# A change to a kernel

A Trainium2 kernel in raw Bass. Each change is traced through the code before it is run; then its result is given, and at the end why.

## The inputs

From the reference program:

~~~python
kernel_name = 'mk_macaron_d2_jaxref_r8_976b86'
~~~

The reference program's inputs, by name, type and shape:

~~~text
L0_attn_x: float32 [2, 1024, 128]
L0_attn_Wi: float32 [256, 128]
L0_attn_bi: float32 [128]
L0_attn_Wf: float32 [256, 128]
L0_attn_bf: float32 [128]
L0_attn_Wg: float32 [256, 128]
L0_attn_bg: float32 [128]
L0_attn_Wo: float32 [256, 128]
L0_attn_bo: float32 [128]
L0_attn_Weg: float32 [128, 128]
L0_attn_beg: float32 [128]
L0_attn_gamma: float32 [128]
L0_attn_beta: float32 [128]
L0_ffn_Wqkv: float32 [6, 128, 3072]
L0_ffn_q_scale: float32 [6, 64]
L0_ffn_k_scale: float32 [6, 64]
L0_ffn_Wo: float32 [6, 1024, 128]
L0_ffn_ln_g: float32 [6, 128]
L0_ffn_ln_b: float32 [6, 128]
L0_ffn_W1: float32 [6, 128, 682]
L0_ffn_b1: float32 [6, 682]
L0_ffn_W2: float32 [6, 341, 128]
L0_ffn_b2: float32 [6, 128]
L1_attn_weight_qkv: float32 [128, 384]
L1_attn_out_w: float32 [128, 128]
L1_attn_out_b: float32 [128]
L1_ffn_wg1: float32 [128, 32]
L1_ffn_bg1: float32 [32]
L1_ffn_wg2: float32 [32, 40]
L1_ffn_bg2: float32 [40]
L1_ffn_We: float32 [20, 128, 128]
L1_ffn_be: float32 [20, 128]
~~~

## The kernel

This version passes the check below. Parts that the changes do not touch are left out, as marked.

~~~python
import itertools
from contextlib import ExitStack
import numpy as np
import concourse.bass as bass
from concourse import mybir
F32 = mybir.dt.float32
F16 = mybir.dt.float16
BF16 = mybir.dt.bfloat16
I32 = mybir.dt.int32
ALU = mybir.AluOpType
ACT = mybir.ActivationFunctionType
AX = mybir.AxisListType
P = 128
B, T = 2, 1024
NT = T // P
DEPTH, HEADS, DH, WIN = 6, 16, 64, 32
PAIRS = HEADS // 2
HALF = PAIRS // 2
NW = P // WIN
KEYS = 2 * WIN
INNER = HEADS * DH
FF = int(P * 4 * 2 / 3)
FFC = [(0, 128), (128, 128), (256, FF - 256)]
PAD = WIN + 1
# ... lines 25 to 29 left out
CUBIC = 0.6127962418008075, -2.0433132272690373, 1.8766156262487985
NEG = -1e30
LV = 9
EXPERTS, TOPK, GH = 20, 2, 32
def rope_tables():
    half = np.arange(0, DH, 2, dtype=np.float32)
# ... lines 36 to 41 left out
    scale = (base[None, :] ** power[:, None]).astype(np.float32)
    scale = np.concatenate([scale, scale], -1)
# ... lines 44 to 54 left out
def rsqrt_steps(dve, done, at, y, v, t, first, part=None):
# ... lines 56 to 61 left out
    scale, linear, constant = CUBIC
# ... lines 63 to 78 left out
def is_zero(t):
    return isinstance(t, int) and t == 0
def settle(eng, c):
    eng.sem_inc(c.settled, 1)
# ... lines 83 to 85 left out
        def _(sp):
            for sem in sems:
                sp.sem_inc(sem, 1)
class Chip:
    pass
def scope(nc, ctx):
    def sb(name, shape, dt=F32):
        return ctx.enter_context(nc.sbuf_tensor(name, shape, dt))
    def ps(name, shape, dt=F32):
        return ctx.enter_context(nc.psum_tensor(name, shape, dt))
    held = []
    def sem(name):
        if not held:
            ctx.callback(give_back)
        held.append(nc.alloc_semaphore(name=name))
        return held[-1]
    def give_back():
# ... lines 103 to 109 stand in the diff
        rows = sb("rows", [P, P])
# ... lines 111 to 116 stand in the diff
        c.col = {name: DEPTH * LV + i for i, name in enumerate(single)}
        with nc.Block() as block:
            @block.gpsimd
            def _(pool):
                pool.memset(c.ident[:, :], 0.0).then_inc(ident_done, 1)
                pool.memset(rows[:, :], 0.0).then_inc(cleared, 1)
                pool.wait_ge(ident_done, 1)
                pool.affine_select(out=c.ident[:, :], in_=c.ident[:, :], compare_op=ALU.not_equal, fill=1.0,
                                   base=0, pattern=[[-1, P]], channel_multiplier=1).then_inc(ident_done, 1)
                pool.wait_ge(ident_done, 2)
                settle(pool, c)
# ... lines 128 to 139 stand in the diff
                with nc.allow_non_contiguous_dma(reason="short vectors"):
# ... lines 141 to 148 stand in the diff
                act.wait_ge(mask_in, 16)
                act.copy(c.mask[:, :, :], maskf[:, :, :]).then_inc(copied, 1)
# ... lines 151 to 159 stand in the diff
                pe.wait_ge(x_in, 16 * B)
                for g in range(4):
                    for j in range(4):
                        last = pe.transpose(turned[g][:, j, :], xt[:, g * 4 + j, :], c.ident[:, :])
# ... lines 164 to 170 stand in the diff
        stats = sb(name + "stats", [P, NGR, 4, 6])
        mv = sb(name + "mv", [P, NGR, 4, 2])
# ... lines 173 to 189 stand in the diff
                    for j in range(4):
# ... lines 191 to 197 stand in the diff
            @block.vector
            def _(dve):
                for g in range(NGR):
                    dve.wait_ge(tok_ready, g + 1)
                    for j in range(4):
                        dve.bn_stats(stats[:, g, j, :], tok[g][:, j, :]).then_inc(stat, 1)
                for g in range(NGR):
                    dve.wait_ge(stat, 4 * (g + 1))
                    for j in range(4):
                        dve.bn_aggr(mv[:, g, j, :], stats[:, g, j, :]).then_inc(aggr, 1)
                dve.wait_ge(aggr, 4 * NGR)
                dve.tensor_copy(var[:, :], mv[:, :, :, 1].rearrange("p g j -> p (g j)")).then_inc(var_ready, 1)
# ... lines 210 to 221 stand in the diff
                        gain, offset = (c.cols[:, c.col[x]:c.col[x] + 1] for x in affine)
                        act.activation(dst[:, b, s:s + GT], back[g][:, :], ACT.Identity, bias=offset, scale=gain).then_inc(out_done, 1)
                    else:
                        act.copy(dst[:, b, s:s + GT], back[g][:, :]).then_inc(out_done, 1)
def residual_phase(nc, c, name, scale):
    with ExitStack() as ctx:
        _, _, sem = scope(nc, ctx)
        done = sem(name)
        with nc.Block() as block:
            @block.vector
            def _(dve):
                for b in range(B):
                    dve.scalar_tensor_tensor(out=c.X[:, b, PAD:PAD + T], in0=c.xA[:, b, PAD:PAD + T], scalar=scale, in1=c.X[:, b, PAD:PAD + T],
                                             op0=ALU.mult, op1=ALU.add).then_inc(done, 1)
QUADS = HEADS // 4
# ... lines 237 to 239 left out
SPAN = 4
# ... lines 241 to 245 left out
RING = NW + 1
# ... lines 247 to 254 left out
    stage = n // (2 * SPAN)
    return stage, stage % DEPTH, n % 2, SPAN * (stage // DEPTH % 2) + n // 2 % SPAN
def pair_place(g):
    stage, layer, _, t = place(2 * g)
# ... lines 259 to 287 left out
    last = (t + 1) * P - 1 + FIRST_SLOT
# ... lines 289 to 310 left out
        def sem(name):
            return new("m_" + name)
        self.weights_in, self.expand_in, self.tables_in, self.wvo_in = (
            [sem(f"{x}{i}") for i in range(2)] for x in ("weights_in", "expand_in", "tables_in", "wvo_in"))
        self.stage_in, self.wvo_saved = sem("stage_in"), sem("wvo_saved")
        self.k_saved, self.k_fetched, self.v_saved, self.v_fetched = (
            [sem(f"{x}{b}") for b in range(B)] for x in ("k_saved", "k_fetched", "v_saved", "v_fetched"))
        self.wv_turned, self.wv_ready, self.wvo_done, self.wvo_ready = (
            sem("wv_turned"), sem("wv_ready"), sem("wvo_done"), sem("wvo_ready"))
        self.cleared = sem("cleared")
# ... lines 321 to 327 left out
        self.summed = sem("summed")
# ... lines 329 to 351 left out
def tensor_program(pe, c, s):
    bank = c.bank
# ... lines 354 to 356 left out
    ge, sb = bank[:, 3072:3584], bank[:, 3584:4096]
# ... lines 358 to 395 left out
        stage = place(n)[0]
# ... lines 397 to 404 left out
        stage = place(n)[0]
# ... lines 406 to 439 left out
        for pair in range(half * HALF, (half + 1) * HALF):
# ... lines 441 to 450 left out
        stage = place(n)[0]
# ... lines 452 to 456 left out
        for hq in range(4):
# ... lines 458 to 465 left out
        for quad in range(QUADS):
# ... lines 467 to 472 left out
        _, _, b, t = place(n)
# ... lines 474 to 479 left out
        for quad in range(QUADS):
# ... lines 481 to 492 left out
    def turn_weights(stage, half):
        pe.wait_ge(s.stage_in, 32 * (stage + 1))
        if stage:
            pe.wait_ge(s.wvo_ready, 4 * stage)
        claim("vp", s.wv_ready, 2 * stage + half + 1)
        for k in range(HALF):
            pair = half * HALF + k
            last = pe.transpose(vp[:, k * P:(k + 1) * P], c.Wv[:, pair * P:(pair + 1) * P], c.ident[:, :])
        last.then_inc(s.wv_turned, 1)
    def join_weights(stage, hq):
        pe.wait_ge(s.wv_ready, 2 * stage + 2)
        claim("vp", s.wvo_ready, 4 * stage + hq + 1)
        par = hq % 2
        rows = slice(64 * par, 64 * par + 64)
        for quad in range(QUADS):
            pair = 2 * quad + hq // 2
            last = pe.matmul(vp[:, quad * P:(quad + 1) * P], c.WvT[rows, pair, :], c.Wo[rows, pair, :], start=True, stop=True)
        last.then_inc(s.wvo_done, 1)
    def make_weights(f, half):
        stage, quarter = divmod(f, SPAN)
# ... lines 513 to 518 left out
    def rows(g):
# ... lines 520 to 599 left out
    def gates(g):
        if not pair_ok(g):
            return
        stage = pair_place(g)[0]
        pe.wait_ge(s.expand_in[stage % 2], 48 * (stage // 2 + 1))
# ... lines 605 to 614 left out
        stage = pair_place(g)[0]
# ... lines 616 to 622 left out
    def contract(g):
        if not pair_ok(g):
            return
        stage = pair_place(g)[0]
        pe.wait_ge(s.f_prod, 3 * g + 3)
        claim("of", s.f_x, g + 1)
# ... lines 629 to 638 stand in the diff
    for f in range(LAST):
        i = 2 * f
# ... lines 641 to 712 left out
def vector_program(dve, c, s):
    bank = c.bank
# ... lines 715 to 719 left out
    def swapped(a):
# ... lines 721 to 760 left out
        stage, _, _, t = place(n)
# ... lines 762 to 856 left out
        _, _, b, t = place(n)
# ... lines 858 to 949 left out
        layer = pair_place(g)[1]
# ... lines 951 to 957 left out
    def finish(g):
        if not pair_ok(g):
            return
        _, layer, t = pair_place(g)
# ... lines 962 to 1039 left out
def scalar_program(act, c, s):
    bank = c.bank
    qk, vp, of, sc = bank[:, 0:1024], bank[:, 1024:1536], bank[:, 1536:2048], bank[:, 2048:3072]
    ge, sb = bank[:, 3072:3584], bank[:, 3584:4096]
# ... lines 1044 to 1092 left out
    def take_k(n, half):
# ... lines 1094 to 1104 left out
        for par in range(2):
            rows = slice(64 * par, 64 * par + 64)
# ... lines 1107 to 1117 left out
        _, _, b, t = place(n)
# ... lines 1119 to 1138 left out
    def take_weights(stage, half):
        act.wait_ge(s.wv_turned, 2 * stage + half + 1)
        if stage:
            act.wait_ge(s.wvo_done, 4 * stage)
        act.copy(c.WvT[:, half * HALF:(half + 1) * HALF, :], vp.rearrange("p (k m) -> p k m", m=P)).then_inc(s.wv_ready, 1)
    def keep_weights(stage, hq):
        act.wait_ge(s.wvo_done, 4 * stage + hq + 1)
        if stage >= 2:
            act.wait_ge(s.v_done, NW * 2 * SPAN * (stage - 1))
            act.wait_ge(s.wvo_saved, 16 * (stage - 1))
        act.copy(c.Wvo[stage % 2][:, hq, :], vp).then_inc(s.wvo_ready, 1)
    def keep_made(i, half):
        stage, quarter = divmod(i, SPAN)
# ... lines 1152 to 1157 left out
    def scale(g):
        if not pair_ok(g):
            return
        layer = pair_place(g)[1]
# ... lines 1162 to 1197 left out
    def take_y_back(i):
# ... lines 1199 to 1202 left out
        gain, offset = (c.cols[:, c.col[a]:c.col[a] + 1] for a in ("L0_attn_gamma", "L0_attn_beta"))
# ... lines 1204 to 1216 left out
    def take_y_rows(i):
# ... lines 1218 to 1224 left out
        act.copy(c.yrow[:, :], vp[:, 0:GCOLS]).then_inc(s.y_taken, 1)
    def take_b_back(i):
# ... lines 1227 to 1231 left out
        act.copy(c.xA[:, :, at:at + P], vp[:, 0:GCOLS].rearrange("p (b k) -> p b k", b=B)).then_inc(s.b_ready, 1)
    def gelu(g):
        if not pair_ok(g):
            return
        layer = pair_place(g)[1]
# ... lines 1237 to 1239 left out
        for i in (2, 0, 1):
            w = FFC[i][1]
            gate = (of[0:w, 0:GCOLS], of[0:w, GCOLS:], vp[0:w, 0:GCOLS])[i]
            k = layer * LV + 6 + i
            act.activation(c.fg[0:w, i, :], gate, ACT.Gelu, bias=c.cols[0:w, k:k + 1]).then_inc(s.f_gelu, 1)
        act.activation(c.scrap[:, :], c.ones[:, 0:1], ACT.Exp).then_inc(s.table_loaded, 1)
    beg = c.cols[:, c.col["L0_attn_beg"]:c.col["L0_attn_beg"] + 1]
    for vg in c.vg:
# ... lines 1248 to 1257 stand in the diff
        step_g.begin(f)
        step.begin(f)
# ... lines 1260 to 1339 left out
def pool_program(pool, c, s):
# ... lines 1341 to 1343 left out
    def shift(n):
        if not tile_ok(n):
            return
        stage, layer, b, t = place(n)
# ... lines 1348 to 1368 left out
    def move_k(n):
# ... lines 1370 to 1377 left out
        for par in range(2):
            rows = slice(64 * par, 64 * par + 64)
# ... lines 1380 to 1419 left out
    def shift_rows(g):
        if not pair_ok(g):
            return
        _, layer, t = pair_place(g)
# ... lines 1424 to 1430 left out
        if t == SPAN:
            pool.tensor_copy(c.fx[64:P, :, 1:], c.xB[64:P, :, at:at + P - 1]).then_inc(s.fx_ready, 1)
            pool.wait_ge(s.fx_ready, done + 2)
            pool.tensor_copy(c.fx[64:P, :, 0:1], c.fcol[64:P, layer, :].unsqueeze(2)).then_inc(s.fx_ready, 1)
# ... lines 1435 to 1437 left out
        if t == SPAN - 1:
            pool.tensor_copy(c.fcol[64:P, layer, :].unsqueeze(2), c.xB[64:P, :, at + P - 1:at + P]).then_inc(s.row_kept, 1)
            pool.wait_ge(s.row_kept, ROWS_KEPT[g])
    def add_h(f):
        for t in range(NT):
            if added_at(t) == f:
                at = PAD + t * P
                pool.wait_ge(s.h_ready, P * (t + 1))
                pool.tensor_tensor(c.xA[:, :, at:at + P], c.h[t % 2][:, :, :], c.xA[:, :, at:at + P], ALU.add).then_inc(s.y_added, 1)
    def add_y(f):
        g = f + 2
        if not from_recurrence(g):
            return
# ... lines 1451 to 1460 stand in the diff
    pool.memset(c.cn[:, :, :], 0.0).then_inc(s.zeroed, 1)
    pool.memset(c.h[1][:, :, :], 0.0).then_inc(s.zeroed, 1)
    pool.wait_ge(s.cleared, 8)
# ... lines 1464 to 1485 left out
def sync_program(sp, c, s):
    def halves(buf, at):
        return [buf[64 * par:64 * par + 64, :, par, at:at + WIN] for par in range(2)]
    def load_recurrence():
        sp.wait_ge(s.wvo_done, 4 * DEPTH)
# ... lines 1491 to 1512 left out
    def save_v(stage):
        if stage < 0 or stage // DEPTH % 2:
            return
        for n in (2 * SPAN * stage + 6, 2 * SPAN * stage + 7):
# ... lines 1517 to 1519 left out
            sp.dma_start(c.v_kept[stage % DEPTH, n % 2], c.Vw[n % 2][:, (NW * SPAN - 1) % RING, :]).then_inc(s.v_saved[n % 2], 16)
    def fetch_v(stage):
        if stage < 0 or stage // DEPTH % 2 == 0:
            return
        for n in (2 * SPAN * stage, 2 * SPAN * stage + 1):
            sp.wait_ge(s.pv_done, n - 1)
            sp.wait_ge(s.v_saved[n % 2], 16 * kept_of(n - 2))
            sp.dma_start(c.Vw[n % 2][:, (NW * SPAN - 1) % RING, :], c.v_kept[stage % DEPTH, n % 2]).then_inc(s.v_fetched[n % 2], 16)
    for stage in range(STAGES + 1):
        layer, first = stage % DEPTH, SPAN * (stage // DEPTH % 2)
        here = stage < STAGES
# ... lines 1531 to 1543 stand in the diff
            load_recurrence()
        save_k(stage - 2)
# ... lines 1546 to 1548 left out
        if here:
            if stage >= DEPTH:
                sp.wait_ge(s.v_done, NW * 2 * SPAN * (stage - 1))
                sp.wait_ge(s.wvo_saved, 16 * max(layer + 1, min(DEPTH, stage - 1)))
# ... lines 1553 to 1563 stand in the diff
    for i in range(2):
        sp.wait_ge(s.weights_in[i], 16 * (STAGES // 2))
        sp.wait_ge(s.tables_in[i], 16 * (STAGES // 2))
        sp.wait_ge(s.expand_in[i], 48 * (STAGES // 2))
        sp.wait_ge(s.wvo_in[i], 16 * (STAGES - DEPTH) // 2)
    sp.wait_ge(s.stage_in, 32 * DEPTH)
    for b in range(B):
        sp.wait_ge(s.k_saved[b], 16 * KEPT[-1])
# ... lines 1572 to 1620 stand in the diff
        c.ssq, c.floor, c.nv, c.rnorm, c.ntmp = (sb(x, [P, STATS]) for x in ("ssq", "floor", "nv", "rnorm", "ntmp"))
# ... lines 1622 to 1629 stand in the diff
        c.fx, c.fxnT = sb("fx", [P, GROUP, P]), sb("fxnT", [P, GCOLS])
        c.fxn, c.axn, c.yxn, c.bxn = (sb(x, [P, GROUP, P]) for x in ("fxn", "axn", "yxn", "bxn"))
# ... lines 1632 to 1636 left out
        c.Weg = sb("Weg", [P, P])
        c.h = [sb(f"h{i}", [P, B, P]) for i in range(2)]
# ... lines 1639 to 1645 stand in the diff
                sync_program(sp, c, s)
            @block.gpsimd
            def _(pool):
                pool.memset(c.xB[:, :, 0:PAD], 0.0).then_inc(s.cleared, 1)
                pool_program(pool, c, s)
            @block.tensor
            def _(pe):
                tensor_program(pe, c, s)
            @block.vector
            def _(dve):
                vector_program(dve, c, s)
            @block.scalar
            def _(act):
                scalar_program(act, c, s)
class Experts:
    pass
def experts_weights(nc, c, ctx):
    sb, _, sem = scope(nc, ctx)
# ... lines 1664 to 1668 left out
def load_experts(nc, c, x, sp):
    sp.dma_start(x.wg1[:, :], c.d["L1_ffn_wg1"]).then_inc(x.gate_in, 16)
    with nc.allow_non_contiguous_dma(reason="a short vector to a column"):
        sp.dma_start(x.bg1[:, :], c.d["L1_ffn_bg1"].rearrange("(p a) -> p a", a=1)).then_inc(x.small_in, 16)
    sp.dma_start(x.wg2[:, :], c.d["L1_ffn_wg2"]).then_inc(x.small_in, 16)
    sp.dma_start(x.bg2[:, :], c.d["L1_ffn_bg2"].partition_broadcast(P)).then_inc(x.small_in, 16)
    sp.dma_start(x.be[:, :], c.d["L1_ffn_be"]).then_inc(x.small_in, 16)
    sp.dma_start(x.We[:, :, :], c.d["L1_ffn_We"].rearrange("e p n -> p e n")).then_inc(x.w_in, 16)
def experts_phase(nc, c, nm, w):
    E, N16 = EXPERTS, B * NT
    EP = E + 8 - TOPK
    Z, BANKS = 4, E // 4
    with ExitStack() as ctx:
        sb, ps, sem = scope(nc, ctx)
        hT = sb("hT" + nm, [GH, B, T])
        lg, pb, gates = sb("lg" + nm, [P, N16, E]), sb("pb" + nm, [P, N16, EP]), sb("gates" + nm, [P, N16, EP])
# ... lines 1685 to 1687 left out
        xt = [sb(f"ext{b}" + nm, [P, P]) for b in range(B)]
        y = [[sb(f"ey{b}{i}" + nm, [P, P]) for i in range(2)] for b in range(B)]
        gates_now = [sb(f"gates_now{b}" + nm, [P, E]) for b in range(B)]
        z_ps, o_ps = ps("ez" + nm, [P, E * P]), ps("eo" + nm, [P, 512])
        l_ps, g_ps = ps("el" + nm, [P, 512]), ps("eg" + nm, [P, 512])
        h_ps = [z_ps[0:GH, g * 512:(g + 1) * 512] for g in range(4)]
        gt_ps = [(l_ps, g_ps)[g % 2][0:E, :] for g in range(4)]
# ... lines 1695 to 1702 stand in the diff
                def number(b, t):
                    return b, t, t * B + b
                body(*number(0, 0), None)
                body(*number(1, 0), number(0, 0))
                with eng.Fori(1, NT) as t:
                    body(*number(0, t), number(1, t - 1))
                    body(*number(1, t), number(0, t))
                last(*number(1, NT - 1))
            @block.gpsimd
# ... lines 1712 to 1733 stand in the diff
                for g in range(4):
                    pe.matmul(h_ps[g], w.wg1[:, :], c.xA[:, g // 2, PAD + (g % 2) * GT:PAD + (g % 2 + 1) * GT],
                              start=True, stop=True).then_inc(h_done, 1)
                pe.wait_ge(w.small_in, 16 * 4)
                for n in range(N16):
# ... lines 1739 to 1744 left out
                def turn_gates():
                    pe.wait_ge(topped, N16 + 1)
                    for g in range(4):
                        if g >= 2:
                            pe.wait_ge(gt_ready, g - 1)
                        for j in range(4):
                            last = pe.transpose(gt_ps[g][:, j * P:(j + 1) * P], gates[:, 4 * g + j, 0:E], c.ident[:, :])
# ... lines 1752 to 1771 stand in the diff
                act.wait_ge(w.small_in, 16 * 4)
                for g in range(4):
                    act.wait_ge(h_done, g + 1)
                    act.activation(hT[:, g // 2, (g % 2) * GT:(g % 2 + 1) * GT], h_ps[g], ACT.Gelu, bias=w.bg1[:, :]).then_inc(gelu, 1)
                act.wait_ge(soft, 3)
                act.activation(pb[:, :, 0:E], lg[:, :, :], ACT.Exp).then_inc(exped, 1)
                for g in range(4):
                    act.wait_ge(gt_turned, g + 1)
                    act.copy(gT[:, g // 2, (g % 2) * GT:(g % 2 + 1) * GT], gt_ps[g]).then_inc(gt_ready, 1)
            @block.vector
            def _(dve):
# ... lines 1783 to 1800 left out
                step(dve.tensor_tensor(pb[:, :, 0:E], pb[:, :, 0:E], wide(sm[:, :]), ALU.mult))
                for n in range(N16):
                    last = dve.max(top[:, n, :], pb[:, n, 0:E])
                step(last)
                step(dve.tensor_copy(drop[:, :, 0:TOPK], top[:, :, 0:TOPK]))
                for n in range(N16):
                    dve.match_replace(out=gates[:, n, :], in_to_replace=drop[:, n, :], in_values=pb[:, n, :],
# ... lines 1808 to 1824 stand in the diff
                            dve.tensor_scalar(acc, z, gate, None, ALU.mult).then_inc(y_done, 1)
# ... lines 1826 to 1831 stand in the diff
    with ExitStack() as ctx:
        sb, ps, sem = scope(nc, ctx)
# ... lines 1834 to 1836 left out
        V = sb("V", [P, B * NT, P])
# ... lines 1838 to 1842 left out
        bank = ps("a_banks", [P, 8 * 512])
        part = lambda i, n=1: bank[:, i * 512:(i + n) * 512]
        w_in, rounded, made, evacuated, turned_w = sem("fa_w_in"), sem("fa_rounded"), sem("fa_made"), sem("fa_evacuated"), sem("fa_turned_w")
        with nc.Block() as block:
            @block.sync
            def _(sp):
                sp.dma_start(w[:, :], c.d["L1_attn_weight_qkv"]).then_inc(w_in, 16)
                sp.dma_start(ow[:, :], c.d["L1_attn_out_w"]).then_inc(w_in, 16)
            @block.vector
            def _(dve):
# ... lines 1853 to 1857 left out
                for lo in (0, P - BAND):
                    rows = slice(lo, lo + BAND)
                    dve.tensor_copy(c.xA[rows, :, PAD:PAD + T], xh[rows, :, :]).then_inc(rounded, 1)
                    dve.tensor_copy(w[rows, :], wh[rows, :]).then_inc(rounded, 1)
# ... lines 1862 to 1879 left out
            def _(act):
                for what in range(2):
                    for g in range(4):
                        act.wait_ge(made, 4 * what + g + 1)
                        act.activation((qT, kT)[what][:, g // 2, (g % 2) * GT:(g % 2 + 1) * GT], part(4 * what + g), ACT.Copy,
                                       scale=(float(P) ** -0.5, 1.0)[what]).then_inc(evacuated, 1)
# ... lines 1886 to 1892 left out
        y_done, y_ready, o_done, added = sem("fa_y_done"), sem("fa_y_ready"), sem("fa_o_done"), sem("fa_added")
        start_at_one(nc, [scored, exped, pt_ready, y_ready, added, p_turned, y_done])
        s_ps, t_ps, y_ps, o_ps = [part(0, 2), part(2, 2)], part(4, 2), part(6), part(7)
        with nc.Block() as block:
# ... lines 1897 to 1904 left out
            def _(pool):
                with pool.Fori(0, NT) as t:
                    for b in range(B):
                        n = t * B + b
                        pool.wait_ge(scored, t * B + 1)
                        settle(pool, c)
                        pool.tensor_copy(qs[b][:, :], qT[:, b, bass.ds(t * P, P)]).then_inc(q_taken, 1)
            @block.tensor
            def _(pe):
# ... lines 1914 to 1933 left out
                def output(b, t, n):
                    pe.wait_ge(y_ready, n + 1 + 1)
                    pe.wait_ge(added, n + 1)
                    pe.matmul(o_ps[:, 0:P], owT[:, :], yT[b][:, :], start=True, stop=True).then_inc(o_done, 1)
# ... lines 1938 to 1949 left out
            def _(dve):
# ... lines 1951 to 1960 left out
                def add(b, t, n):
                    dve.wait_ge(o_done, n + 1)
                    at = t * P + PAD
                    bias = c.cols[:, c.col["L1_attn_out_b"]:c.col["L1_attn_out_b"] + 1]
                    dve.scalar_tensor_tensor(out=c.X[:, b, bass.ds(at, P)], in0=o_ps[:, 0:P], scalar=bias,
                                             in1=c.X[:, b, bass.ds(at, P)], op0=ALU.add, op1=ALU.add).then_inc(added, 1)
# ... lines 1967 to 2000 left out
def output_phase(nc, c, src, out):
    with ExitStack() as ctx:
        sb, ps, sem = scope(nc, ctx)
        turned = [ps(f"o_turned{i}", [P, 4, P]) for i in range(4)]
        ot = sb("ot", [P, B * NT, P])
        o_turned, o_copied, stored = sem("o_turned"), sem("o_copied"), sem("stored")
        with nc.Block() as block:
            @block.tensor
            def _(pe):
                for g in range(4):
                    for j in range(4):
                        b, t = g // 2, (g % 2) * 4 + j
                        last = pe.transpose(turned[g][:, j, :], src[:, b, PAD + t * P:PAD + (t + 1) * P], c.ident[:, :])
                    last.then_inc(o_turned, 1)
            @block.vector
            def _(dve):
                for g in range(4):
                    dve.wait_ge(o_turned, g + 1)
                    dve.tensor_copy(ot[:, 4 * g:4 * g + 4, :], turned[g][:, :, :]).then_inc(o_copied, 1)
            @block.sync
            def _(sp):
                for g in range(4):
                    b, t = g // 2, (g % 2) * 4
                    sp.wait_ge(o_copied, g + 1)
                    sp.dma_start(out[b, t * P:(t + 4) * P, :].rearrange("(t p) f -> p t f", p=P),
                                 ot[:, 4 * g:4 * g + 4, :]).then_inc(stored, 16)
                sp.wait_ge(stored, 16 * 4)
def program(nc, names, *aps):
    d = dict(zip(names, aps))
    out = aps[-1]
    with ExitStack() as ctx:
        sb, ps, sem = scope(nc, ctx)
# ... lines 2033 to 2035 left out
        stage = 5
        c.depth = DEPTH
        c.X, c.xA = (sb(x, [P, B, PAD + T]) for x in ("X", "xA"))
        c.ident, c.identb = sb("ident", [P, P]), sb("identb", [P, P], BF16)
# ... lines 2040 to 2042 left out
        c.tables = dram("tables", (DEPTH, P, 4, NT, DH))
        c.wvo_kept = dram("wvo_kept", (DEPTH, P, 4, QUADS * P))
        c.k_kept, c.v_kept = dram("k_kept", (DEPTH, B, P, PAIRS, WIN)), dram("v_kept", (DEPTH, B, P, QUADS * P))
# ... lines 2046 to 2058 stand in the diff
            full_attention_phase(nc, c)
        if stage >= 5:
            norm_phase(nc, c, "norm_h", c.X, c.xA)
            experts_phase(nc, c, "moe2", w)
        output_phase(nc, c, c.X, out)
_INS = ['L0_attn_x', 'L0_attn_Wi', 'L0_attn_bi', 'L0_attn_Wf', 'L0_attn_bf', 'L0_attn_Wg', 'L0_attn_bg', 'L0_attn_Wo',
        'L0_attn_bo', 'L0_attn_Weg', 'L0_attn_beg', 'L0_attn_gamma', 'L0_attn_beta', 'L0_ffn_Wqkv', 'L0_ffn_q_scale',
# ... lines 2066 to 2080 left out
~~~

## The check

Each version is built for the chip and then run in the instruction-level simulator with its race detector on. The run must end, and the outputs must be finite and agree with the reference within bounds. A version can fail by a data race, a semaphore race, a deadlock, NaN or inf, wrong values, a read of memory that it has not written, or a refusal by the build. The simulator fills memory that was never written with NaN and refuses most reads of bytes that still belong to an earlier tile.

## Change 1, to the kernel above

~~~diff
--- before.py
+++ after.py
@@ -103,7 +103,7 @@
         nc.clear_and_free_semaphores(held)
         nc.all_engine_barrier()
     return sb, ps, sem
-def load_phase(nc, c, d):
+def load_phase(nc, c, d, s, made, rope, qks, rope_in, stored):
     with ExitStack() as ctx:
         sb, ps, sem = scope(nc, ctx)
         xt = sb("xt", [P, B * NT, P])
@@ -111,6 +111,9 @@
         maskf = sb("maskf", [P, NT, KEYS])
         turned = [ps(f"ld_turned{i}", [P, 4, P]) for i in range(4)]
         turned_rows = ps("ld_turned_rows", [P, P])
+        turned_wv = [ps(f"ld_turned_wv{i}", [P, 512]) for i in range(2)]
+        joined = [turned[hq][:, :, :].rearrange("f t p -> f (t p)") for hq in range(4)]
+        x_copied, swapped, multiplied = sem("x_copied"), sem("tb_swapped"), sem("tb_multiplied")
         x_in, cleared, rows_in, mask_in = sem("x_in"), sem("ld_cleared"), sem("rows_in"), sem("mask_in")
         ident_done, x_turned, rows_turned, copied = sem("ident_done"), sem("x_turned"), sem("rows_turned"), sem("copied")
         single = ["L0_attn_bi", "L0_attn_bf", "L0_attn_bo", "L0_attn_bg", "L0_attn_beg", "L0_attn_gamma", "L0_attn_beta", "L1_attn_out_b"]
@@ -128,12 +131,18 @@
                 pool.tensor_copy(c.identb[:, :], c.ident[:, :]).then_inc(copied, 1)
                 pool.memset(c.xA[:, :, 0:PAD], 0.0).then_inc(cleared, 1)
                 pool.memset(c.ones[:, :], 1.0).then_inc(cleared, 1)
+                for buf in c.KT:
+                    pool.memset(buf[:, :, :, :], 0.0).then_inc(s.cleared, 1)
+                for buf in c.Vw:
+                    pool.memset(buf[:, :, :], 0.0).then_inc(s.cleared, 1)
             @block.sync
             def _(sp):
                 for b in range(B):
                     sp.dma_start(xt[:, b * NT:(b + 1) * NT, :],
                                  d["L0_attn_x"][b].rearrange("(t p) f -> p t f", p=P)).then_inc(x_in, 16)
                 sp.dma_start(maskf[:, :, :], d["mask"]).then_inc(mask_in, 16)
+                first_loads(sp, c, s, rope, qks, rope_in)
+                store_tables(sp, c, made, multiplied, stored)
             @block.scalar
             def _(act):
                 act.wait_ge(cleared, 1)
@@ -141,8 +150,8 @@
                     layered = [("L0_ffn_ln_g", 0, 0, P), ("L0_ffn_ln_b", 1, 0, P), ("L0_ffn_b2", 2, 0, P)]
                     layered += [("L0_ffn_b1", 3 + i, s, w) for i, (s, w) in enumerate(FFC)]
                     layered += [("L0_ffn_b1", 6 + i, FF + s, w) for i, (s, w) in enumerate(FFC)]
-                    for name, row, s, w in layered:
-                        act.dma_start(rows[row:DEPTH * LV:LV, 0:w], d[name][:, s:s + w]).then_inc(rows_in, 16)
+                    for name, row, lo, w in layered:
+                        act.dma_start(rows[row:DEPTH * LV:LV, 0:w], d[name][:, lo:lo + w]).then_inc(rows_in, 16)
                     for name in single:
                         act.dma_start(rows[c.col[name]:c.col[name] + 1, :],
                                       d[name].rearrange("(a f) -> a f", a=1)).then_inc(rows_in, 16)
@@ -151,9 +160,15 @@
                 act.wait_ge(x_turned, 4)
                 for g in range(4):
                     b, t = g // 2, (g % 2) * 4
-                    act.copy(c.X[:, b, PAD + t * P:PAD + (t + 4) * P], turned[g][:, :, :].rearrange("f t p -> f (t p)")).then_inc(copied, 1)
+                    act.copy(c.X[:, b, PAD + t * P:PAD + (t + 4) * P], turned[g][:, :, :].rearrange("f t p -> f (t p)")).then_inc(x_copied, 1)
+                for half in range(2):
+                    act.wait_ge(s.wv_turned, half + 1)
+                    act.copy(c.WvT[:, half * HALF:(half + 1) * HALF, :], turned_wv[half][:, :].rearrange("p (k m) -> p k m", m=P)).then_inc(s.wv_ready, 1)
                 act.wait_ge(rows_turned, 1)
                 act.copy(c.cols[:, :], turned_rows[:, :]).then_inc(copied, 1)
+                for hq in range(4):
+                    act.wait_ge(s.wvo_done, hq + 1)
+                    act.copy(c.Wvo[0][:, hq, :], joined[hq]).then_inc(s.wvo_ready, 1)
             @block.tensor
             def _(pe):
                 pe.wait_ge(ident_done, 2)
@@ -164,7 +179,32 @@
                     last.then_inc(x_turned, 1)
                 pe.wait_ge(rows_in, 16 * (9 + len(single)))
                 pe.transpose(turned_rows[:, :], rows[:, :], c.ident[:, :]).then_inc(rows_turned, 1)
-def norm_phase(nc, c, name, src, dst, affine=None, loads=None):
+                pe.wait_ge(s.stage_in, 32)
+                for half in range(2):
+                    for k in range(HALF):
+                        pair = half * HALF + k
+                        last = pe.transpose(turned_wv[half][:, k * P:(k + 1) * P], c.Wv[:, pair * P:(pair + 1) * P], c.ident[:, :])
+                    last.then_inc(s.wv_turned, 1)
+                pe.wait_ge(s.wv_ready, 2)
+                for hq in range(4):
+                    pe.wait_ge(x_copied, hq + 1)
+                    rows_of = slice(64 * (hq % 2), 64 * (hq % 2) + 64)
+                    for quad in range(QUADS):
+                        pair = 2 * quad + hq // 2
+                        last = pe.matmul(joined[hq][:, quad * P:(quad + 1) * P], c.WvT[rows_of, pair, :], c.Wo[rows_of, pair, :], start=True, stop=True)
+                    last.then_inc(s.wvo_done, 1)
+            @block.vector
+            def _(dve):
+                dve.wait_ge(rope_in, 16 * 3)
+                for i in range(2):
+                    halves = [qks[:, j, :].rearrange("p (l a d) -> p l a d", a=2, d=DH // 2) for j in (i, 2 + i)]
+                    for a in range(2):
+                        dve.tensor_copy(halves[1][:, :, a, :], halves[0][:, :, 1 - a, :]).then_inc(swapped, 1)
+                dve.wait_ge(swapped, 4)
+                for layer in range(DEPTH):
+                    for i in range(4):
+                        scaled_table(dve, made, rope, qks, layer, i).then_inc(multiplied, 1)
+def norm_phase(nc, c, name, src, dst, affine=None, beside=None):
     NGR = B * NG
     with ExitStack() as ctx:
         sb, ps, sem = scope(nc, ctx)
@@ -173,17 +213,17 @@
         var = sb(name + "var", [P, NGR * 4])
         rstd = sb(name + "rstd", [P, NGR * 4])
         tmp = sb(name + "tmp", [P, NGR * 4])
+        offset_of = sb(name + "offset", [P, NGR * 4])
         xn = sb(name + "xn", [P, NGR, 4, P])
         tok = [ps(f"{name}tok{g}", [P, 4, P]) for g in range(NGR)]
         back = [ps(f"{name}back{g}", [P, 4 * P]) for g in range(NGR)]
         tok_ready, stat, aggr, var_ready, newton = sem(name + "tok_ready"), sem(name + "stat"), sem(name + "aggr"), sem(name + "var_ready"), sem(name + "newton")
         xn_ready, back_ready, out_done = sem(name + "xn_ready"), sem(name + "back_ready"), sem(name + "out_done")
+        offset_ready, xn_scaled = sem(name + "offset_ready"), sem(name + "xn_scaled")
         place = [(g // NG, PAD + (g % NG) * GT) for g in range(NGR)]
         with nc.Block() as block:
-            if loads:
-                @block.sync
-                def _(sp):
-                    loads(sp)
+            if beside:
+                block.sync(beside)
             @block.tensor
             def _(pe):
                 for g, (b, s) in enumerate(place):
@@ -191,7 +231,8 @@
                         last = pe.transpose(tok[g][:, j, :], src[:, b, s + j * P:s + (j + 1) * P], c.ident[:, :])
                     last.then_inc(tok_ready, 1)
                 for g in range(NGR):
-                    pe.wait_ge(xn_ready, 4 * (g + 1))
+                    pe.wait_ge(xn_ready, 2 * (g + 1))
+                    pe.wait_ge(xn_scaled, 2 * (g + 1))
                     for j in range(4):
                         last = pe.transpose(back[g][:, j * P:(j + 1) * P], xn[:, g, j, :], c.ident[:, :])
                     last.then_inc(back_ready, 1)
@@ -210,12 +251,20 @@
                 dve.wait_ge(var_ready, 1)
                 rsqrt_steps(dve, newton, 0, rstd[:, :], var[:, :], tmp[:, :],
                             lambda: dve.tensor_scalar(var[:, :], var[:, :], 1e-5, 0.0, ALU.add, ALU.max))
+                dve.scalar_tensor_tensor(out=offset_of[:, :], in0=mv[:, :, :, 0].rearrange("p g j -> p (g j)"), scalar=-1.0, in1=rstd[:, :],
+                                         op0=ALU.mult, op1=ALU.mult).then_inc(offset_ready, 1)
                 for g in range(NGR):
-                    for j in range(4):
+                    for j in range(2):
                         dve.tensor_scalar(xn[:, g, j, :], tok[g][:, j, :], mv[:, g, j, 0:1],
                                           rstd[:, g * 4 + j:g * 4 + j + 1], ALU.subtract, ALU.mult).then_inc(xn_ready, 1)
             @block.scalar
             def _(act):
+                act.wait_ge(offset_ready, 1)
+                for g in range(NGR):
+                    for j in range(2, 4):
+                        k = g * 4 + j
+                        act.activation(xn[:, g, j, :], tok[g][:, j, :], ACT.Identity, bias=offset_of[:, k:k + 1],
+                                       scale=rstd[:, k:k + 1]).then_inc(xn_scaled, 1)
                 for g, (b, s) in enumerate(place):
                     act.wait_ge(back_ready, g + 1)
                     if affine:
@@ -629,10 +678,6 @@
         for i, (at, w) in enumerate(FFC):
             last = pe.matmul(of[:, GCOLS:], c.W2[stage % 2][0:w, i, :], c.fg[0:w, i, :], start=(i == 0), stop=(i == 2))
         last.then_inc(s.f_out, 1)
-    for half in range(2):
-        turn_weights(0, half)
-    for hq in range(4):
-        join_weights(0, hq)
     pe.matmul(ge, c.identb[:, :], c.mask[:, :, :].rearrange("p t k -> p (t k)"), start=True, stop=True)
     pe.matmul(sb, c.identb[:, :], c.mask[:, :, :].rearrange("p t k -> p (t k)"), start=True, stop=True).then_inc(s.opened, 1)
     step = Steps(recur)
@@ -1248,10 +1293,6 @@
         for b in range(B):
             act.activation(vg[:, :].rearrange("p (k c) -> p c k", k=P)[:, B + b, :], c.ones[:, :], ACT.Identity, bias=beg, scale=0.0).then_inc(s.offset_in, 1)
     act.wait_ge(s.offset_in, 2 * B)
-    for half in range(2):
-        take_weights(0, half)
-    for hq in range(4):
-        keep_weights(0, hq)
     step_g, step = Steps(recur_g), Steps(recur)
     for f in range(LAST):
         i = 2 * f
@@ -1451,10 +1492,6 @@
         at = PAD + pair_place(g)[2] * P
         pool.wait_ge(s.y_ready, TAKEN[g])
         pool.tensor_tensor(c.X[:, :, at:at + P], c.X[:, :, at:at + P], c.yl[:, :].rearrange("p (b k) -> p b k", b=B), ALU.add).then_inc(s.y_in_x, 1)
-    for buf in c.KT:
-        pool.memset(buf[:, :, :, :], 0.0).then_inc(s.cleared, 1)
-    for buf in c.Vw:
-        pool.memset(buf[:, :, :], 0.0).then_inc(s.cleared, 1)
     pool.memset(c.ssq[:, :], 1.0).then_inc(s.cleared, 1)
     pool.memset(c.floor[:, 0:2 * HEADS], 0.0).then_inc(s.cleared, 1)
     pool.memset(c.floor[:, 2 * HEADS:], 1e-5).then_inc(s.cleared, 1)
@@ -1531,13 +1568,13 @@
         if here:
             if stage >= 2:
                 sp.wait_ge(s.k_done, 4 * SPAN * (stage - 1))
-            sp.dma_start(c.Wqk[stage % 2][:, :], c.d["L0_ffn_Wqkv"][layer, :, 0:2 * INNER]).then_inc(s.weights_in[stage % 2], 16)
+            if stage:
+                sp.dma_start(c.Wqk[stage % 2][:, :], c.d["L0_ffn_Wqkv"][layer, :, 0:2 * INNER]).then_inc(s.weights_in[stage % 2], 16)
             if stage >= 2:
                 sp.wait_ge(s.k_prod, 4 * SPAN * (stage - 1))
             sp.dma_start(c.rl[stage % 2][:, :, :].rearrange("p i (t d) -> p i t d", d=DH), c.tables[layer, :, :, first:first + SPAN, :]).then_inc(s.tables_in[stage % 2], 16)
-        if stage < DEPTH:
-            if stage:
-                sp.wait_ge(s.wvo_done, 4 * stage)
+        if 0 < stage < DEPTH:
+            sp.wait_ge(s.wvo_done, 4 * stage)
             sp.dma_start(c.Wv[:, :], c.d["L0_ffn_Wqkv"][layer, :, 2 * INNER:]).then_inc(s.stage_in, 16)
             sp.dma_start(c.Wo[:, :, :], c.d["L0_ffn_Wo"][layer].rearrange("(j p) n -> p j n", p=P)).then_inc(s.stage_in, 16)
         if stage == DEPTH:
@@ -1553,11 +1590,8 @@
                 sp.dma_start(c.Wvo[stage % 2][:, :, :], c.wvo_kept[layer]).then_inc(s.wvo_in[stage % 2], 16)
             if stage >= 2:
                 sp.wait_ge(s.f_out, SPAN * (stage - 1))
-            w1, w2 = c.W1[stage % 2], c.W2[stage % 2]
-            w = FFC[2][1]
-            sp.dma_start(w1[:, :], c.d["L0_ffn_W1"][layer]).then_inc(s.expand_in[stage % 2], 16)
-            sp.dma_start(w2[:, 0:2, :], c.d["L0_ffn_W2"][layer, 0:256, :].rearrange("(j p) n -> p j n", p=P)).then_inc(s.expand_in[stage % 2], 16)
-            sp.dma_start(w2[0:w, 2, :], c.d["L0_ffn_W2"][layer, 256:FF, :]).then_inc(s.expand_in[stage % 2], 16)
+            if stage:
+                expand_in(sp, c, s, stage)
         if stage < DEPTH:
             sp.wait_ge(s.wvo_ready, 4 * (stage + 1))
             sp.dma_start(c.wvo_kept[layer], c.Wvo[stage % 2][:, :, :]).then_inc(s.wvo_saved, 16)
@@ -1572,49 +1606,46 @@
         sp.wait_ge(s.k_fetched[b], 16 * FETCHED[-1])
         sp.wait_ge(s.v_saved[b], 8 * KEPT[-1])
         sp.wait_ge(s.v_fetched[b], 8 * FETCHED[-1])
-def tables_phase(nc, c, d):
-    with ExitStack() as ctx:
-        sb, ps, sem = scope(nc, ctx)
-        rope, qks = sb("rope", [P, 4, NT, DH]), sb("qks", [P, 4, DEPTH * DH])
-        made = [sb(f"tables{i}", [P, 4, NT, DH]) for i in range(DEPTH)]
-        rope_in, swapped, multiplied, stored = sem("rope_in"), sem("tb_swapped"), sem("tb_multiplied"), sem("tb_stored")
-        with nc.Block() as block:
-            @block.sync
-            def _(sp):
-                sp.dma_start(rope[:, :, :, :], d["rope"]).then_inc(rope_in, 16)
-                sp.dma_start(qks[:, 0, :], d["L0_ffn_q_scale"].rearrange("l f -> (l f)").partition_broadcast(P)).then_inc(rope_in, 16)
-                sp.dma_start(qks[:, 1, :], d["L0_ffn_k_scale"].rearrange("l f -> (l f)").partition_broadcast(P)).then_inc(rope_in, 16)
-                for layer in range(DEPTH):
-                    sp.wait_ge(multiplied, 4 * (layer + 1))
-                    sp.dma_start(c.tables[layer], made[layer][:, :, :, :]).then_inc(stored, 16)
-                sp.wait_ge(stored, 16 * DEPTH)
-            @block.vector
-            def _(dve):
-                dve.wait_ge(rope_in, 16 * 3)
-                for i in range(2):
-                    halves = [qks[:, j, :].rearrange("p (l a d) -> p l a d", a=2, d=DH // 2) for j in (i, 2 + i)]
-                    for a in range(2):
-                        dve.tensor_copy(halves[1][:, :, a, :], halves[0][:, :, 1 - a, :]).then_inc(swapped, 1)
-                dve.wait_ge(swapped, 4)
-                for layer in range(DEPTH):
-                    for i in range(4):
-                        scale = qks[:, 2 * (i % 2) + i // 2, layer * DH:(layer + 1) * DH]
-                        dve.tensor_tensor(made[layer][:, i, :, :], rope[:, i, :, :], scale.unsqueeze(1).to_broadcast([P, NT, DH]),
-                                          ALU.mult).then_inc(multiplied, 1)
-def main_phase(nc, c):
+def weight_buffers(c, sb):
+    c.Wqk = [sb(f"Wqk{i}", [P, 2 * INNER]) for i in range(2)]
+    c.Wvo = [sb(f"Wvo{i}", [P, 4, QUADS * P]) for i in range(2)]
+    lent = [sb(f"lent{i}", [P, INNER]) for i in range(3)]
+    c.Wv, c.Wo, c.WvT = lent[0], *(a[:, :].rearrange("p (j n) -> p j n", n=P) for a in lent[1:])
+    c.Wg = lent[0][:, :].rearrange("p (g a n) -> p g a n", g=4, a=2)
+    c.W1 = [sb(f"W1{i}", [P, 2 * FF]) for i in range(2)]
+    c.W2 = [sb(f"W2{i}", [P, 3, P]) for i in range(2)]
+    c.KT = [sb(f"KT{i}", [P, PAIRS, 2, WIN + P]) for i in range(2)]
+    c.Vw = [sb(f"Vw{i}", [P, RING, QUADS * P]) for i in range(2)]
+def expand_in(sp, c, s, stage):
+    layer = stage % DEPTH
+    w1, w2 = c.W1[stage % 2], c.W2[stage % 2]
+    w = FFC[2][1]
+    sp.dma_start(w1[:, :], c.d["L0_ffn_W1"][layer]).then_inc(s.expand_in[stage % 2], 16)
+    sp.dma_start(w2[:, 0:2, :], c.d["L0_ffn_W2"][layer, 0:256, :].rearrange("(j p) n -> p j n", p=P)).then_inc(s.expand_in[stage % 2], 16)
+    sp.dma_start(w2[0:w, 2, :], c.d["L0_ffn_W2"][layer, 256:FF, :]).then_inc(s.expand_in[stage % 2], 16)
+def first_loads(sp, c, s, rope, qks, rope_in):
+    d = c.d
+    sp.dma_start(rope[:, :, :, :], d["rope"]).then_inc(rope_in, 16)
+    sp.dma_start(qks[:, 0, :], d["L0_ffn_q_scale"].rearrange("l f -> (l f)").partition_broadcast(P)).then_inc(rope_in, 16)
+    sp.dma_start(qks[:, 1, :], d["L0_ffn_k_scale"].rearrange("l f -> (l f)").partition_broadcast(P)).then_inc(rope_in, 16)
+    sp.dma_start(c.Wv[:, :], d["L0_ffn_Wqkv"][0, :, 2 * INNER:]).then_inc(s.stage_in, 16)
+    sp.dma_start(c.Wo[:, :, :], d["L0_ffn_Wo"][0].rearrange("(j p) n -> p j n", p=P)).then_inc(s.stage_in, 16)
+    sp.dma_start(c.Wqk[0][:, :], d["L0_ffn_Wqkv"][0, :, 0:2 * INNER]).then_inc(s.weights_in[0], 16)
+    expand_in(sp, c, s, 0)
+def scaled_table(eng, made, rope, qks, layer, i):
+    scale = qks[:, 2 * (i % 2) + i // 2, layer * DH:(layer + 1) * DH]
+    return eng.tensor_tensor(made[layer][:, i, :, :], rope[:, i, :, :], scale.unsqueeze(1).to_broadcast([P, NT, DH]), ALU.mult)
+def store_tables(sp, c, made, multiplied, stored):
+    for layer in range(DEPTH):
+        sp.wait_ge(multiplied, 4 * (layer + 1))
+        sp.dma_start(c.tables[layer], made[layer][:, :, :, :]).then_inc(stored, 16)
+def main_phase(nc, c, s):
     with ExitStack() as ctx:
         sb, ps, sem = scope(nc, ctx)
         c.xB = sb("xB", [P, B, PAD + SPAN * P])
         c.xcol, c.fcol = sb("xcol", [P, DEPTH, B]), sb("fcol", [P, DEPTH, B])
         c.rl = [sb(f"rl{i}", [P, 4, SPAN * DH]) for i in range(2)]
-        c.Wqk = [sb(f"Wqk{i}", [P, 2 * INNER]) for i in range(2)]
-        c.Wvo = [sb(f"Wvo{i}", [P, 4, QUADS * P]) for i in range(2)]
-        lent = [sb(f"lent{i}", [P, INNER]) for i in range(3)]
-        c.Wv, c.Wo, c.WvT = lent[0], *(a[:, :].rearrange("p (j n) -> p j n", n=P) for a in lent[1:])
-        c.Wg = lent[0][:, :].rearrange("p (g a n) -> p g a n", g=4, a=2)
         c.vg, c.vs = ([sb(f"{x}{i}", [P, n * P]) for i in range(2)] for x, n in (("vg", 2 * B), ("vs", 3 * B)))
-        c.W1 = [sb(f"W1{i}", [P, 2 * FF]) for i in range(2)]
-        c.W2 = [sb(f"W2{i}", [P, 3, P]) for i in range(2)]
         c.xq = [sb(f"xq{i}", [P, P]) for i in range(4)]
         c.t1 = [sb(f"t1{i}", [P, 2 * INNER]) for i in range(2)]
         c.t2, c.sq = sb("t2", [P, INNER]), sb("sq", [P, 2 * INNER])
@@ -1622,8 +1653,6 @@
         c.mx = sb("mx", [P, HEADS])
         c.rsum, c.rinv = ([sb(f"{x}{i}", [P, HEADS]) for i in range(2)] for x in ("rsum", "rinv"))
         c.QT = sb("QT", [P, PAIRS, P])
-        c.KT = [sb(f"KT{i}", [P, PAIRS, 2, WIN + P]) for i in range(2)]
-        c.Vw = [sb(f"Vw{i}", [P, RING, QUADS * P]) for i in range(2)]
         c.probs = [sb(f"probs{i}", [P, QUADS, 2, 4, WIN]) for i in range(2)]
         c.PT = sb("PT", [P, 2, QUADS * P])
         c.at = sb("at", [P, P])
@@ -1639,7 +1668,6 @@
         c.ge, c.es, c.oc = sb("ge", [P, 2, B]), sb("es", [P, 3 * B]), sb("oc", [P, B])
         c.cn, c.fcn = sb("cn", [P, 2, B]), sb("fcn", [P, 2, B])
         c.bank = ps("banks", [P, 8 * 512])
-        s = MainSemaphores(sem)
         with nc.Block() as block:
             @block.sync
             def _(sp):
@@ -1695,8 +1723,8 @@
         h_done, gelu, logits = (sem(nm + x) for x in ("h_done", "gelu", "logits"))
         soft, exped, topped = (sem(nm + x) for x in ("soft", "exped", "topped"))
         gt_turned, gt_ready, filled = sem(nm + "gt_turned"), sem(nm + "gt_ready"), sem(nm + "filled")
-        x_taken, z_done, gates_taken, y_done, summed, turned, added = (
-            sem(nm + x) for x in ("x_taken", "z_done", "gates_taken", "y_done", "summed", "turned", "added"))
+        x_taken, z_done, gates_taken, y_done, turned, added = (
+            sem(nm + x) for x in ("x_taken", "z_done", "gates_taken", "y_done", "turned", "added"))
         start_at_one(nc, [added] + 2 * BANKS * [z_done] + E * [y_done])
         with nc.Block() as block:
             def tiles(eng, body, last):
@@ -1712,22 +1740,11 @@
             def _(pool):
                 pool.memset(pb[:, :, E:EP], -1.0).then_inc(filled, 1)
                 pool.memset(drop[:, :, TOPK:8], -1.0).then_inc(filled, 1)
-                def total(b, t, n):
-                    pool.wait_ge(y_done, (n + 1) * E + E)
-                    pool.tensor_tensor(y[b][0][:, :], y[b][0][:, :], y[b][1][:, :], ALU.add).then_inc(summed, 1)
                 def body(b, t, n, before):
                     pool.wait_ge(z_done, BANKS * n + BANKS)
                     settle(pool, c)
                     pool.tensor_copy(xt[b][:, :], c.xA[:, b, bass.ds(PAD + t * P, P)]).then_inc(x_taken, 1)
-                    if is_zero(t):
-                        pool.wait_ge(topped, N16 + 1)
-                    else:
-                        pool.wait_ge(y_done, n * E)
-                    pool.tensor_copy(gates_now[b][:, :],
-                                     gates[:, bass.ds(b * NT + t, 1), 0:E].rearrange("p n e -> p (n e)")).then_inc(gates_taken, 1)
-                    if before:
-                        total(*before)
-                tiles(pool, body, total)
+                tiles(pool, body, lambda b, t, n: None)
             @block.tensor
             def _(pe):
                 pe.wait_ge(w.gate_in, 16)
@@ -1752,20 +1769,23 @@
                         last.then_inc(gt_turned, 1)
                     pe.wait_ge(gt_ready, 4)
                 def output(b, t, n):
-                    pe.wait_ge(summed, n + 1)
+                    pe.wait_ge(y_done, (n + 1) * E + E)
                     pe.wait_ge(added, n + 1)
-                    pe.matmul(o_ps[:, 0:P], y[b][0][:, :], c.ident[:, :], start=True, stop=False)
+                    for i in range(2):
+                        pe.matmul(o_ps[:, 0:P], y[b][i][:, :], c.ident[:, :], start=(i == 0), stop=False)
                     pe.matmul(o_ps[:, 0:P], w.be[:, :], gT[:, b, bass.ds(t * P, P)], start=False, stop=True).then_inc(turned, 1)
                 def body(b, t, n, before):
                     pe.wait_ge(x_taken, n + 1)
                     for i in range(BANKS):
                         if i == 2 and before:
-                            if is_zero(t):
-                                turn_gates()
-                            output(*before)
+                            if not is_zero(t):
+                                output(*before)
                         pe.wait_ge(y_done, n * E + Z * (i + 1))
                         pe.matmul(z_ps[:, i * 512:(i + 1) * 512], xt[b][:, :],
                                   w.We[:, Z * i:Z * i + Z, :].rearrange("p e n -> p (e n)"), start=True, stop=True).then_inc(z_done, 1)
+                    if is_zero(t) and before:
+                        turn_gates()
+                        output(*before)
                 tiles(pe, body, output)
             @block.scalar
             def _(act):
@@ -1808,17 +1828,19 @@
                                       imm_value=0.0).then_inc(topped, 1)
                 dve.wait_ge(topped, N16)
                 dve.tensor_tensor(gates[:, :, 0:E], pb[:, :, 0:E], gates[:, :, 0:E], ALU.subtract).then_inc(topped, 1)
+                dve.wait_ge(topped, N16 + 1)
                 def add(b, t, n):
                     dve.wait_ge(turned, n + 1)
                     at = PAD + t * P
                     dve.scalar_tensor_tensor(out=c.X[:, b, bass.ds(at, P)], in0=o_ps[:, 0:P], scalar=0.5,
                                              in1=c.X[:, b, bass.ds(at, P)], op0=ALU.mult, op1=ALU.add).then_inc(added, 1)
                 def body(b, t, n, before):
+                    dve.tensor_copy(gates_now[b][:, :], gates[:, bass.ds(b * NT + t, 1), 0:E].rearrange("p n e -> p (n e)")).then_inc(gates_taken, 1)
                     dve.wait_ge(gates_taken, n + 1)
                     for e in range(E):
                         if e % Z == 0:
                             dve.wait_ge(z_done, BANKS * n + e // Z + 1 + 2 * BANKS)
-                        if e == 3 * Z and before:
+                        if e == 3 * Z and before and not is_zero(t):
                             add(*before)
                         gate, z, acc = gates_now[b][:, e:e + 1], z_ps[:, e * P:(e + 1) * P], y[b][e % 2][:, :]
                         if e < 2:
@@ -1826,6 +1848,8 @@
                         else:
                             dve.wait_ge(y_done, n * E + e - 1 + E)
                             dve.scalar_tensor_tensor(out=acc, in0=z, scalar=gate, in1=acc, op0=ALU.mult, op1=ALU.add).then_inc(y_done, 1)
+                    if is_zero(t) and before:
+                        add(*before)
                 tiles(dve, body, add)
 def full_attention_phase(nc, c):
     BAND = P // 4
@@ -2046,13 +2070,19 @@
         with ExitStack() as ctx2:
             sb, ps, sem = scope(nc, ctx2)
             c.mask = sb("mask", [P, NT, KEYS], BF16)
-            load_phase(nc, c, d)
-            tables_phase(nc, c, d)
-            norm_phase(nc, c, "an", c.X, c.xA)
-            main_phase(nc, c)
+            weight_buffers(c, sb)
+            s = MainSemaphores(sem)
+            with ExitStack() as ctx3:
+                sb, ps, sem = scope(nc, ctx3)
+                rope, qks, rope_in = sb("rope", [P, 4, NT, DH]), sb("qks", [P, 4, DEPTH * DH]), sem("rope_in")
+                made = [sb(f"tables{i}", [P, 4, NT, DH]) for i in range(DEPTH)]
+                stored = sem("tb_stored")
+                load_phase(nc, c, d, s, made, rope, qks, rope_in, stored)
+                norm_phase(nc, c, "an", c.X, c.xA, beside=lambda sp: sp.wait_ge(stored, 16 * DEPTH))
+            main_phase(nc, c, s)
         w = experts_weights(nc, c, ctx)
         if stage >= 3:
-            norm_phase(nc, c, "norm_e", c.X, c.xA, loads=lambda sp: load_experts(nc, c, w, sp))
+            norm_phase(nc, c, "norm_e", c.X, c.xA, beside=lambda sp: load_experts(nc, c, w, sp))
             experts_phase(nc, c, "moe1", w)
         if stage >= 4:
             norm_phase(nc, c, "norm_f", c.X, c.xA)
~~~

### Trace

1. Hunks in order.
- `load_phase` gains parameters, PSUM `turned_wv[0..1]`, the alias `joined` on `turned`, and semaphores `x_copied`, `swapped`, `multiplied`.
- The `KT`/`Vw` memsets (`s.cleared`), the first loads, `store_tables`, stage-0 weight making and the table products move into `load_phase`. A loop name `s` becomes `lo`.
- `norm_phase` gains `offset_of`, `offset_ready` and `xn_scaled`. VectorE normalises `j` 0..1 and ScalarE `j` 2..3, both from `tok[g]`.
- The tensor, scalar and pool programs lose their stage-0 blocks. `sync_program` skips stage-0 loads.
- `tables_phase` is removed, and the weight buffers and `MainSemaphores` move to `ctx2`.
- Experts: `summed` and `total` are removed, the `gates_now` copy moves to VectorE, `output` gains a matmul, and `turn_gates`, `output` and `add` move for `t == 0`.
- `program`: new scopes, `beside`.

2. Load-phase PSUM space. Each `turned[i]` is 4·128·4 = 2048 B, four banks in all. `turned_rows` is 512 B and `turned_wv` is 2 × 2048 B. The total is 10752 B of 16384 B. Each transpose writes a 512 B piece at a multiple of 512 B, so no output straddles a bank. The placement lines for `turned_wv` after the 512 B tensor are not printed.

3. Load-phase order on `turned`.
- ScalarE copies `turned[g]` after `x_turned >= 4`. TensorE overwrites it as `joined[hq]` after `pe.wait_ge(x_copied, hq + 1)`.
- TensorE reaches `joined` only after `pe.wait_ge(s.wv_ready, 2)`, and those copies follow the four `x` copies on ScalarE.
- ScalarE reads `joined[0]` at `wvo_done >= 1` while TensorE writes `joined[1]`, which is another bank.
- Does ScalarE read `turned_wv[0]` while TensorE writes `turned_wv[1]`? It does, from `wv_turned >= 1`. This is harmless if each tensor starts on a bank edge, and the placement is unseen.
- The read of `turned_rows` follows both `wv_turned` waits, so no write into `turned_wv` is pending then.

4. Counts handed to the main phase.
- `stage_in` reaches 32 from the `Wv` and `Wo` loads, which matches `pe.wait_ge(s.stage_in, 32)`.
- `wv_turned` = 2, `wv_ready` = 2, `wvo_done` = 4 and `wvo_ready` = 4, the values the removed stage-0 calls left. Stage 1 waits for `wvo_ready >= 4` and `wv_turned >= 3`, which is consistent.
- `weights_in[0]` gets 16 and `expand_in[0]` gets 48 from `first_loads`, so the final totals are unchanged.
- `s.cleared`: 4 in the load phase, then `xB`, `ssq` and two `floor` memsets give 8, the constant in `pool.wait_ge(s.cleared, 8)`.
- The removed calls also ran `claim("vp", ...)`, whose body is left out.

5. Tables. `rope_in` needs 48 from three DMAs. `swapped` needs 4 and gets 2 × 2. `multiplied` reaches 4 for layer 0 and 24 for layer 5. `stored` lives in `ctx3`, and `sp.wait_ge(stored, 16 * DEPTH)` waits for 96 in the "an" norm before `made` is freed and before `c.tables` is read. The SBUF total cannot be formed from the printed lines. `rope` and `made` take 8 KiB + 6 × 8 KiB beside about 91 KiB of weight buffers.

6. Names in `load_phase`. The list comprehensions over `(s, w)` have their own scope, and the `for` loop now uses `lo`, so `s.wv_turned` still names the semaphore object inside the ScalarE block.

7. `norm_phase`, operands. `offset_of` is −mean · rstd. Then `Identity` with `scale=rstd[:, k:k + 1]` and `bias=offset_of[:, k:k + 1]` gives x · rstd − mean · rstd, the same value. Both pointers are fp32 columns in SBUF. `xn_ready` and `xn_scaled` each rise by 2 per group, matching `2 * (g + 1)`. Whether `rsqrt_steps` ends with a wait on `rstd` is left out.

8. `norm_phase`, PSUM banks. `tok[g]` has shape `[P, 4, P]` fp32, so 2048 B per partition, which is one bank over all four quadrants. With four groups, `tok` and `back` together fill all eight banks, so each `tok[g]` is exactly one bank. After the change two engines read it:
- VectorE: `dve.tensor_scalar(xn[:, g, j, :], tok[g][:, j, :], ...)` for `j` 0, 1, bytes 0..1023.
- ScalarE: `act.activation(xn[:, g, j, :], tok[g][:, j, :], ACT.Identity, ...)` for `j` 2, 3, bytes 1024..2047.

Is anything placed between them? VectorE issues the `offset_of` instruction with `.then_inc(offset_ready, 1)` and goes straight into `g = 0, j = 0` with no wait. ScalarE has one wait, `act.wait_ge(offset_ready, 1)`, and then starts at `g = 0, j = 2`. ScalarE never waits on `xn_ready`, and VectorE never waits on `xn_scaled`. Both engines therefore begin on `tok[0]` at the same event and walk groups 0, 1, 2, 3 in the same order. For the last group as well, nothing orders the two readers of `tok[3]`.

9. Is a read beside a read allowed there? The Trainium skill, "PSUM — Partial Sum Buffer", states that any two engines on one bank and quadrant at once raise a collision error. It includes a ScalarE read against a VectorE read, also on disjoint columns, and says that colliding readers can get wrong data. Both reads cover partitions 0..127, so they share every quadrant. This is an unordered bank conflict in the first norm ("an") and in each later one.

10. Experts, VectorE. `dve.wait_ge(topped, N16 + 1)` covers the first copy out of `gates` into `gates_now`. The copy into `gates_now[b]` for tile n overwrites what tile n − 2 read. During tile n − 1, `e = 2` waited for `y_done >= (n − 1)·20 + 21`, which includes all 20 increments of tile n − 2. `gates_taken >= n + 1` guards the following read.

11. Experts, `y[b]`. `output(n)` waits for `y_done >= (n + 1)·20 + 20`, which is the offset 20 plus all of tile n.
- Does tile n + 2 overwrite `y[b]` too early? For a middle tile, `add(n)` runs in body n + 1 and waits for `turned >= n + 1`, before body n + 2 starts.
- For `t = 0`, `add(0)` now ends body 1, still ahead of body 2.
- TensorE runs `output(0)` after the five matmuls of body 1. These need `y_done` up to 40, that is tile 0 complete, which does not depend on `turned`. No cycle forms.
- `output(1)` needs `added >= 2`, which comes from the initial 1 plus `add(0)`.
- The accumulation group is start, middle, stop on one bank region.

12. Weighing. The semaphore counts of steps 4, 5, 10 and 11 agree. A refusal for space, or trouble from the unseen `claim` bookkeeping, remains possible but is not shown by any printed line. The one fault that the printed lines establish is the pair of unordered ScalarE and VectorE reads of the `tok[g]` banks. It is present on every schedule and is met in the "an" norm, before the main phase. The forecast is a failure by PSUM bank conflict, with a pass as the lesser possibility if the detector lets read-against-read in a bank go.

Verdict before the run: it fails with a data race (chance of passing: 17 in 100).

### Result

The version failed with a data race.

~~~text
PsumBankConflict: PSUM bank conflict (core 0): Activation READ(antok0) and the earlier DVE READ(antok0) both use PSUM bank 0, partitions 0-31, and nothing orders them: the earlier instruction is DVE instruction #73 and engine Activation is only synchronized with DVE instructions through #71.
Prior Instruction I-358 : DVE TensorScalarPtr out=[dt.float32@anxn_set+128:[[2048, 128], [1, 128]]] in=[dt.float32@antok0_set+128:[[512, 128], [1, 128]], dt.float32@anmv_set+2:[[32, 128], [1, 1]], dt.float32@anrstd_set+1:[[16, 128], [1, 1]]] op0=AluOpType.subtract reverse0=False op1=AluOpType.mult reverse1=False apply_transpose=False is_tensor_scalar_addr=False is_scalar_tensor_tensor=False is_tensor_tensor_scan=False negate_second_output=False  update:S[anxn_ready]++1
Current Instruction I-368 : ACT Activation wait:S[anoffset_ready]>=1 out=[dt.float32@anxn_set+256:[[2048, 128], [1, 128]]] in=[dt.float32@antok0_set+256:[[512, 128], [1, 128]], dt.float32@anoffset_set+2:[[16, 128], [1, 1]], dt.float32@anrstd_set+2:[[16, 128], [1, 1]], 0] func=ActivationFunctionType.Identity  update:S[anxn_scaled]++1
~~~

## Trying a fix

Step 8 found this fault: DVE #73 reads `antok0` for `j` 1, the Activation for `j` 2, and `anoffset_ready` orders only through #71. ScalarE must wait for both `xn_ready` increments of its group; waiting there keeps the split, with VectorE free to advance to another bank.

~~~diff
--- before.py
+++ after.py
@@ -262,4 +262,5 @@
                 act.wait_ge(offset_ready, 1)
                 for g in range(NGR):
+                    act.wait_ge(xn_ready, 2 * (g + 1))
                     for j in range(2, 4):
                         k = g * 4 + j
~~~

`xn_ready` reaches `2 * (g + 1)` only after VectorE's last read of `tok[g]`, so ScalarE has that bank alone while VectorE reads later groups' banks. VectorE never waits on `xn_scaled`, so no cycle forms. All `norm_phase` calls share the line. The risk is a hidden fault in the main phase or the reordered experts, whose printed counts agree; the left-out `claim` body remains uncertain. A pass is more likely. Chance of passing: 77 in 100.

The patched version passed the check.

The pass confirms the order that the patch adds: `act.wait_ge(xn_ready, 2 * (g + 1))` keeps ScalarE off a group's bank until VectorE's two reads end. It cures the fault; the patched version was not run on a chip. "ScalarE must wait" is too strong: VectorE waiting on `xn_scaled` would also order the pair. Given up is the overlap within one group, which the bank forbids; the split stays.

## Why change 1 failed

The rule that decides is in the Trainium skill, "PSUM — Partial Sum Buffer": two engines on one bank and quadrant at once collide, read against read and disjoint columns included. A chip would be harmed too wherever the two reads overlap in time, by a collision error and, for the most part, wrong data in the readers. Before the change ScalarE did not read `tok`, so no such pair existed.

The trace in hindsight. Steps 8 and 9 decided it. Step 2 adds its total wrongly: by the shapes, 8192 + 512 + 4096 B is 12800 B, not 10752 B (that sum counts one `turned_wv` only). The weight buffers of step 5 come to about 92 KiB rather than 91 KiB. Step 1 says that `sync_program` skips the stage-0 loads, but the load of `c.rl` from `c.tables` is still issued there at stage 0. None of these slips touches the verdict. The first run settles the closing doubt of step 12, that read against read might be let go: it is reported. That run also reached the "an" norm, so the build found space (step 5), and nothing was reported for `turned_wv` (steps 2, 3), whose placement is unprinted. Step 4 rested on the left-out `claim` body and step 7 on the left-out `rsqrt_steps`; the patched version passed with both as they stood. Step 8 took four groups though `NG` is not printed; the message bears it out, since its row step of 16 for `anrstd` is `NGR * 4`.

To carry over. When work on a PSUM tile is split between two of TensorE, VectorE and ScalarE, compute which bank and quadrant each share lies in. A split by columns inside one 2 KiB bank, with a 32-partition quadrant in common, can collide even if both engines only read, unless semaphores order the two.
